# A change to a kernel

A Trainium2 kernel in raw Bass. Each change is traced through the code before it is run; then its result is given, and at the end why.

## The inputs

From the reference program:

~~~python
kernel_name = 'mk_decoder_postln_d1_seqx_r4_838ca9'
~~~

The reference program's inputs, by name, type and shape:

~~~text
x: float32 [2, 512, 1024]
ctx_4096: float32 [2, 1024, 1024]
L0_attn_in_proj_w: float32 [1024, 4096]
L0_attn_conv_w: float32 [2048, 4]
L0_attn_conv_b: float32 [2048]
L0_attn_x_proj_w: float32 [96, 2048]
L0_attn_dt_proj_w: float32 [2048, 64]
L0_attn_dt_bias: float32 [2048]
L0_attn_A_log: float32 [2048, 16]
L0_attn_D_param: float32 [2048]
L0_attn_out_proj_w: float32 [1024, 2048]
L0_attn_dt_ln_w: float32 [64]
L0_attn_B_ln_w: float32 [16]
L0_attn_C_ln_w: float32 [16]
L0_xattn_Wq: float32 [1536, 1024]
L0_xattn_Wk: float32 [384, 1024]
L0_xattn_Wv: float32 [384, 1024]
L0_xattn_Wo: float32 [1024, 1536]
L0_ffn_w1: float32 [3584, 1024]
L0_ffn_w1_scale: float32 [28, 8]
L0_ffn_w3: float32 [3584, 1024]
L0_ffn_w3_scale: float32 [28, 8]
L0_ffn_w2: float32 [1024, 3584]
L0_ffn_w2_scale: float32 [8, 28]
~~~

## The kernel

This version passes the check below. Parts that the changes do not touch are left out, as marked.

~~~python
from collections import namedtuple
from collections import namedtuple
from contextlib import ExitStack
import numpy as np
import concourse.bass as bass
from concourse import mybir
F32 = mybir.dt.float32
F32R = mybir.dt.float32r
ALU = mybir.AluOpType
ACT = mybir.ActivationFunctionType
AX_X = mybir.AxisListType.X
P = 128
B, L, H = 2, 512, 1024
TOK = B * L
HT = H // P
DIN, NS, R, KC = 2048, 16, 64, 4
IT = DIN // P
E = R + 2 * NS
ZN = IT - 2
CTX = 1024
NH, KV, HD = 16, 4, 96
G = NH // KV
S = CTX + L
ST = S // P
QT = L // P
FF = 3584
FT = FF // P
RMS_EPS, LN_EPS = 1e-6, 1e-5
BASE = 16640
TOP = 229344
LINE = 512
class Phase:
    def __init__(self, nc):
        self.nc, self.banks, self.sems = nc, ExitStack(), []
    def bank(self, name, shape):
        return self.banks.enter_context(self.nc.psum_tensor(name, shape, F32))
    def sem(self, name):
        self.sems.append(self.nc.alloc_semaphore(name))
        return self.sems[-1]
    def release(self):
        left = sorted(s.num for s in self.sems)
        while left:
            n = 1
            while n < len(left) and left[n] == left[0] + n:
                n += 1
            self.nc.sync.sem_clear(range(left[0], left[0] + n))
            left = left[n:]
        for s in self.sems:
            self.nc.release_semaphore(s)
        self.banks.close()
class Arena:
    def __init__(self, nc, phase, at=BASE):
        self.nc, self.phase, self.at = nc, phase, at
    def __call__(self, name, shape, dt=F32):
        size = 4
        for n in shape[1:]:
            size *= n
        size = (size + 31) // 32 * 32
        assert self.at + size <= TOP, (self.phase, name, self.at + size - TOP)
        t = self.nc.alloc_sbuf_tensor_at(f"{self.phase}_{name}", list(shape), dt, offset=self.at)
        self.at += size
        return t
    def align(self):
        self.at += (BASE - self.at) % LINE
# ... lines 65 to 71 stand in the diff
Projection = namedtuple("Projection", "sync scalar vector gpsimd tensor r_done dt_done")
Scan = namedtuple("Scan", "sync scalar vector gpsimd tensor load_parameters load_rows load_dt load_u load_xs product early")
class OutputSteps:
    AHEAD, ROUNDED = 2, 1
    def __init__(self, nc, res, d):
        def sem(n):
            return res.sem("step_" + n)
        self.nc, self.d = nc, d
        last = Arena(nc, "step", TOP - 4 * B * IT * L + 4 * 4 * 2 * L)
        self.a_hi, self.a_lo = ([last(f"{n}{s}", [P, L], F32R) for s in range(2)] for n in ("a_hi", "a_lo"))
        self.a, self.gate = ([last(f"{n}{s}", [P, L]) for s in range(2)] for n in ("a", "gate"))
        w0, w_hi0, w_lo0 = last("w0", [P, H]), last("w_hi0", [P, H], F32R), last("w_lo0", [P, H], F32R)
        self.w = [w0, last("w1", [P, H])]
        assert last.at <= TOP - 4 * B * IT * L + 4 * 4 * 2 * L + 4 * HT * TOK
        self.rest = last
        low = Arena(nc, "step", TOP - 4 * B * IT * L)
        self.wraw = [low("wraw0", [P, HT, KV * HD])]
        self.w_hi = [w_hi0, low("w_hi1", [P, H], F32R)]
        assert low.at <= TOP - 4 * B * IT * L + 4 * 4 * 2 * L
        self.wraw.append(last("wraw1", [P, HT, KV * HD]))
        self.w_lo = [w_lo0, last("w_lo1", [P, H], F32R)]
        self.a_ld = [sem(f"a_ld{s}") for s in range(2)]
        self.w_ld = [sem(f"w_ld{s}") for s in range(2)]
        self.silu_done, self.gated = sem("silu_done"), sem("gated")
        self.hi_done, self.lo_done, self.used = sem("hi_done"), sem("lo_done"), sem("used")
    def load(self, sp, n):
        s = n % 2
        if n >= 2:
            sp.wait_ge(self.lo_done, 2 * (n - 2) + 2)
        sp.dma_start(self.a[s][:], self.d["y"][IT + n]).then_inc(self.a_ld[s], 16)
        sp.dma_start(self.gate[s][:], self.d["z"][IT + n]).then_inc(self.a_ld[s], 16)
        sp.dma_start(self.w[s][:], self.d["w_out"][n]).then_inc(self.w_ld[s], 16)
    def silu(self, act, n):
        s = n % 2
        act.wait_ge(self.a_ld[s], 32 * (n // 2 + 1))
        self.nc.scalar.activation(self.gate[s][:], self.gate[s][:], ACT.Silu).then_inc(self.silu_done, 1)
    def product(self, pool, n):
        s = n % 2
        pool.wait_ge(self.silu_done, n + 1)
        self.nc.gpsimd.tensor_tensor(self.a[s][:], self.a[s][:], self.gate[s][:], ALU.mult).then_inc(self.gated, 1)
    def round(self, act, n):
        s = n % 2
        if n >= 2:
            act.wait_ge(self.used, n - 1)
        act.wait_ge(self.w_ld[s], 16 * (n // 2 + 1))
        self.nc.scalar.activation(self.w_hi[s][:], self.w[s][:], ACT.Copy).then_inc(self.hi_done, 1)
        act.wait_ge(self.gated, n + 1)
        self.nc.scalar.activation(self.a_hi[s][:], self.a[s][:], ACT.Copy).then_inc(self.hi_done, 1)
    def remainders(self, dve, n):
        s = n % 2
        dve.wait_ge(self.hi_done, 2 * n + 1)
        self.nc.vector.tensor_tensor(self.w_lo[s][:], self.w[s][:], f32(self.w_hi[s][:]), ALU.subtract).then_inc(self.lo_done, 1)
        dve.wait_ge(self.hi_done, 2 * n + 2)
        self.nc.vector.tensor_tensor(self.a_lo[s][:], self.a[s][:], f32(self.a_hi[s][:]), ALU.subtract).then_inc(self.lo_done, 1)
class FirstLoads:
    FROM, KT, KH = 112 * 1024, NH * HD // P, NH * HD // P // 2
    HEAD = B * NH - 6
    def __init__(self, nc, res):
        at = Arena(nc, "first", BASE + self.FROM)
        self.wo = at("wo", [P, self.KH, P])
        at = Arena(nc, "first", BASE + self.FROM + 4 * 2 * TOK)
        self.a = at("a", [P, self.KT, L])
        assert at.at <= BASE + self.FROM + 4 * HT * TOK
        at = Arena(nc, "first", BASE + self.FROM - 4 * self.KH * P)
        self.wo_next = at("wo_next", [P, self.KH, P])
        self.a_ld, self.wo_ld = res.sem("first_a_ld"), res.sem("first_wo_ld")
    def load(self, sp, d, attn):
        sp.dma_start(self.wo[:], d["w_o"][0]).then_inc(self.wo_ld, 16)
        sp.dma_start(self.wo_next[:], d["w_o"][1]).then_inc(self.wo_ld, 16)
        sp.dma_start(self.a[:], attn[:, :, 0].rearrange("i p l -> p i l")).then_inc(self.a_ld, 16)
def mamba_in(nc, res, d, ps_all, scan):
    sb = Arena(nc, "in")
    def sem(n):
        return res.sem("in_" + n)
    NT = 2 * IT - ZN
    ND = 4
    xc = nc.alloc_sbuf_tensor_at("xc", [P, B * IT, L], F32, offset=TOP - 4 * B * IT * L)
    x = sb("x", [P, HT, TOK])
    x_hi = sb("x_hi", [P, HT, TOK], F32R)
# ... lines 151 to 158 stand in the diff
    xpw = sb("xpw", [P, IT, E])
    xpw_hi = [sb(f"xpw_hi{s}", [P, E], F32R) for s in range(2)]
    xpw_lo = [sb(f"xpw_lo{s}", [P, E], F32R) for s in range(2)]
    cw = sb("cw", [P, IT, KC])
    cb = sb("cb", [P, IT])
    lnw = sb("lnw", [E, 1])
    eps = sb("eps", [E, 1])
    meanw = sb("meanw", [E, E])
    zero = sb("zero", [P, P], F32R)
    xc_hi = [sb(f"xc_hi{s}", [P, B, L], F32R) for s in range(2)]
    xc_lo = [sb(f"xc_lo{s}", [P, B, L], F32R) for s in range(2)]
    ssm, sq, rms = acc[0][0:E], acc[1][0:E], pre[0][0:E]
    bcn, dtr = acc[0][R:E], pre[1][0:R + 1]
    tail = Arena(nc, "in_tail")
    ee, ll, dd = ([tail(f"{n}{s}", [P, B, L]) for s in range(ND)] for n in ("ee", "ll", "dd"))
    uu = [tail(f"uu{s}", [P, B, L]) for s in range(2)]
    assert tail.at <= BASE + 8 * HT * TOK
    assert sb.at <= TOP - 4 * B * IT * L
    ps, ps_dt = [ps_all[:, 0:2], ps_all[:, 2:4]], [ps_all[:, 4:6], ps_all[:, 6:8]]
    ps_xp, ps_ms = ps_dt[0][0:E], ps_dt[1][0:E]
    ps_x, ps_t = [ps_dt[0], ps_dt[1], ps[0]], ps[1]
    x_ld = [sem(f"x_ld{k}") for k in range(HT)]
    w_ld = [sem(f"w_ld{s}") for s in range(2)]
    z_st = [sem(f"z_st{s}") for s in range(2)]
    xc_st = sem("xc_st")
    par_ld, bc_st = sem("par_ld"), sem("bc_st")
    x_hi_done, x_lo_done = sem("x_hi_done"), sem("x_lo_done")
    w_hi_done, w_lo_done = sem("w_hi_done"), sem("w_lo_done")
    init_done, zeroed = sem("init_done"), sem("zeroed")
    main_done, conv_step = sem("main_done"), sem("conv_step")
    left = sem("left")
    xc_done, xc_hi_done, xc_lo_done = sem("xc_done"), sem("xc_hi_done"), sem("xc_lo_done")
    xpw_hi_done, xpw_done, xproj_done = sem("xpw_hi_done"), sem("xpw_done"), sem("xproj_done")
    ssm_done, sq_done, ms_done = sem("ssm_done"), sem("sq_done"), sem("ms_done")
    rms_done, rr_done, n_done = sem("rms_done"), sem("rr_done"), sem("n_done")
    dtw_ld = sem("dtw_ld")
    dt_st = [sem(f"dt_st{s}") for s in range(ND)]
    u_st = [sem(f"u_st{s}") for s in range(2)]
    bc_done, one_set = sem("bc_done"), sem("one_set")
    dt_mm, abs_done, e_done, l_done = sem("dt_mm"), sem("abs_done"), sem("e_done"), sem("l_done")
    t_done, c_done, r_done, dt_done, u_done = sem("t_done"), sem("c_done"), sem("r_done"), sem("dt_done"), sem("u_done")
    XP_LAST = IT + 1
    xc4 = xc[:].rearrange("p (b i) l -> p b i l", b=B)
    z, dt, u, xc_out = (d[n].rearrange("(b i) p l -> i p b l", b=B) for n in ("z", "dt", "u", "xc"))
    def sync(sp):
        def next_w(m, s):
            sp.wait_ge(w_lo_done, m + 1)
            sp.dma_start(w[s][:], d["w_in"][m + 2]).then_inc(w_ld[s], 16)
        def store_gate(m, s):
            sp.wait_ge(left, m + 2)
            sp.dma_start(z[m - IT], xz[s][:, :, KC - 1:]).then_inc(z_st[s], 16)
        def store_conv(m):
            sp.wait_ge(xc_done, m + 1)
            sp.dma_start(xc_out[m], xc4[:, :, m, :]).then_inc(xc_st, 16)
        for s in range(2):
            sp.dma_start(w[s][:], d["w_in"][s]).then_inc(w_ld[s], 16)
            for k in range(4 * s, 4 * s + 4):
                sp.dma_start(x[:, k], d["x_t"][k]).then_inc(x_ld[k], 16)
        sp.dma_start(cw[:], d["conv_w"]).then_inc(par_ld, 16)
        sp.dma_start(cb[:], d["conv_b"]).then_inc(par_ld, 16)
        sp.dma_start(xpw[:], d["x_proj"]).then_inc(par_ld, 16)
        sp.dma_start(meanw[:], d["mean_w"]).then_inc(par_ld, 16)
        sp.dma_start(lnw[0:R], d["dt_ln"]).then_inc(par_ld, 16)
        sp.dma_start(lnw[R:R + NS], d["b_ln"]).then_inc(par_ld, 16)
        sp.dma_start(lnw[R + NS:E], d["c_ln"]).then_inc(par_ld, 16)
        next_w(0, 0)
        next_w(1, 1)
        scan.load_parameters(sp)
        with sp.Fori(1, IT // 2) as j:
            for s in range(2):
                store_conv(2 * j + s - 2)
                next_w(2 * j + s, s)
        sp.wait_ge(w_lo_done, NT)
        sp.dma_start(dtw[:], d["dt_w"]).then_inc(dtw_ld, 16)
        for s in range(2):
            store_conv(IT - 2 + s)
        for s in range(2):
            store_gate(IT + s, s)
        sp.wait_ge(bc_done, 1)
        sp.dma_start(d["bc"].rearrange("b r l -> r b l"), bcn).then_inc(bc_st, 16)
# ... lines 239 to 251 left out
    def scalar(act):
        def split_w(s, load):
            act.wait_ge(w_ld[s], load)
            nc.scalar.activation(w_hi[s][:], w[s][:], ACT.Copy).then_inc(w_hi_done, 1)
# ... lines 256 to 263 left out
        for k in range(HT):
            act.wait_ge(x_ld[k], 16)
            nc.scalar.activation(x_hi[:, k], x[:, k], ACT.Copy).then_inc(x_hi_done, 1)
# ... lines 267 to 314 left out
    def vector(dve):
        def split_w(s, n):
            dve.wait_ge(w_hi_done, n)
            nc.vector.tensor_tensor(w_lo[s][:], w[s][:], f32(w_hi[s][:]), ALU.subtract).then_inc(w_lo_done, 1)
# ... lines 319 to 327 left out
        for k in range(HT):
            dve.wait_ge(x_hi_done, k + 1)
            nc.vector.tensor_tensor(x_lo[:, k], x[:, k], f32(x_hi[:, k]), ALU.subtract).then_inc(x_lo_done, 1)
# ... lines 331 to 393 left out
    def tensor(pe):
        def main(m, s, between=None, at=0):
            pe.wait_ge(w_lo_done, m + 1)
            pe.wait_ge(left, m)
            for k in range(HT):
# ... lines 399 to 401 left out
                for b in range(B):
                    c = slice(b * L, (b + 1) * L)
                    last = three_passes(nc, ps[s][:, b], w_hi[s][:, k], w_lo[s][:, k], x_hi[:, k, c], x_lo[:, k, c],
# ... lines 405 to 415 left out
        for b in range(B):
            nc.tensor.matmul(ps_xp[:, b], zero[:, 0:E], x_hi[:, 0, 0:L], start=True, stop=False)
# ... lines 418 to 442 left out
def mamba_scan(nc, res, d, ps_all, steps):
# ... lines 444 to 460 left out
    for c in range(1, NCH):
        k, v, z = ([(kind, n * c - (kind == "z") * 2 + i, step) for i in range(n)]
                   for kind, n, step in (("k", KF, 8), ("v", CV, 8), ("z", 2, 4)))
        PLAN.append([k[0], v[0], z[0], k[1], v[1], z[1], k[2]])
    PLAN.append([("z", q, 4) for q in range(ZN, NZ)])
    PLAN.append([("o", m, 4 if m < 4 else 6) for m in range(HT)])
# ... lines 467 to 479 left out
    def at(k):
        return Arena(nc, "scan", BASE + 1024 * k)
    late = TOP - 4 * B * IT * L
    wk, wv = at(0)("wk", [P, HT, KW]), at(12)("wv", [P, HT, KW])
    cx = [at(24)("cx0", [P, HT, TOKS]), Arena(nc, "scan", at(112).at + 64)("cx1", [P, HT, TOKS])]
    ya = at(0)("ya", [P, IT, L])
    zs = Arena(nc, "scan", at(112).at + 64)("zs", [P, GN, L])
# ... lines 487 to 494 left out
    dbx_at = Arena(nc, "scan", at(96).at + 64)
    dbx = [dbx_at(f"dbx{s}", [P, 2 * L]) for s in range(SL)]
    par = Arena(nc, "scan", late - 6 * 1024)
# ... lines 498 to 502 left out
    last = Arena(nc, "scan", late)
# ... lines 504 to 999 left out
def project_norm_qkv(nc, res, d, ps, heads, steps):
    sb = Arena(nc, "mid")
# ... lines 1002 to 1017 left out
    o = Arena(nc, "mid_o", sb.at - 4 * HT * P * 4)("o", [P, HT, L])
# ... lines 1019 to 1029 left out
    sb.at = high
    sb.align()
# ... lines 1032 to 1284 left out
    def tensor(pe):
        def step(n):
            s, k = n % 2, n
            pe.wait_ge(steps.lo_done, 2 * n + 2)
            for m in range(HT):
                c = slice(m * P, (m + 1) * P)
                last = three_passes(nc, ps[:, m], steps.w_hi[s][:, c], steps.w_lo[s][:, c], steps.a_hi[s][:], steps.a_lo[s][:], k == 0, k == KT - 1)
# ... lines 1292 to 1372 left out
def attention(nc, res, d, ps, attn, ahead):
# ... lines 1374 to 1382 left out
    early = Arena(nc, "at", BASE + 4 * HT * TOK)
# ... lines 1384 to 1389 left out
    early.align()
    low = Arena(nc, "at")
# ... lines 1392 to 1397 left out
    on = [early(f"on{s}", [HD, L]) for s in range(2)]
    late = Arena(nc, "at", TOP - 4 * 4 * HT * L + 1024).align()
# ... lines 1400 to 1467 left out
    def split_kv(act, w, part):
        s = w % 2
        if part < 3:
            c = slice(part * L, (part + 1) * L)
            act.wait_ge(k_ld, 16 * (w + 1))
            nc.scalar.activation(k_hi[s][0:HD, c], k[:, c], ACT.Copy).then_inc(k_hi_done, 1)
        else:
            c = slice((part - 3) * ST // 3, (part - 2) * ST // 3)
# ... lines 1476 to 1485 left out
    def round_first(act):
        act.wait_ge(set_done, SET)
        for part in range(3):
            split_kv(act, 0, part)
        round_queries(act, 0)
        for part in range(3, 6):
            split_kv(act, 0, part)
# ... lines 1493 to 1623 left out
        last.then_inc(t_mm, 1)
    def tensor(pe, banks_free):
        def scores(hd, t):
            s, e = hd // G % 2, hd % NQ
            n = ST * hd + t
            if n >= 2:
                pe.wait_ge(exp_done, n - 1)
            c = slice(t * P, (t + 1) * P)
            nc.tensor.matmul(ps_s[t % 2], k_hi[s][:, c], q_hi[e][:], start=True, stop=False)
            nc.tensor.matmul(ps_s[t % 2], k_hi[s][:, c], q_lo[e][:], start=False, stop=False)
            nc.tensor.matmul(ps_s[t % 2], k_lo[s][:, c], q_hi[e][:], start=False, stop=True).then_inc(s_mm, 1)
        def values(n):
            hd, t = divmod(n, ST)
            pe.wait_ge(p_lo_done, n + 1)
            if t == 0:
                pe.wait_ge(v_lo_done, hd // G + 1)
                if hd >= 2:
                    pe.wait_ge(on_done, 3 * (hd - 1))
            s = hd // G % 2
            three_passes(nc, ps_o[hd % 2], v_hi[s][:, t], v_lo[s][:, t], p_hi[t % NSL][:], p_lo[t % NSL][:],
                         t == 0, t == ST - 1).then_inc(pv_mm, 1)
        for hd in range(NHD):
            w, g = divmod(hd, G)
            pe.wait_ge(row_done, hd + 1)
            pe.wait_ge(q_lo_done, hd + 1)
            if g == 0:
                pe.wait_ge(k_lo_done, w + 1)
            for t in range(ST):
                if hd == 0:
                    banks_free(t)
                scores(hd, t)
                if ST * hd + t >= LAG:
                    values(ST * hd + t - LAG)
                if t in MAX_AT and hd + 1 < NHD:
                    maximum(pe, hd + 1, MAX_AT.index(t))
                if t == 10 and hd + 1 < NHD:
                    transposes(pe, hd + 1)
        for n in range(ST * NHD - LAG, ST * NHD):
            values(n)
    return Heads(sync, scalar, vector, gpsimd, tensor, load_first, set_first, round_first, split_first, row, reduce_max,
                 maximum, transposes, last_store, all_stored, scores_done, exponentials_done, remainders_done,
                 values_done, last_reciprocals, last_divide, divided)
def heads_and_feed_forward(nc, res, d, steps, carried, attn, out, ahead):
    ps = res.bank("heads_ps", [P, 8, L])[:]
    heads, forward = attention(nc, res, d, ps, attn, ahead), None
    early = Phase(nc)
    first = project_norm_qkv(nc, early, d, ps, heads, steps)
    with nc.Block() as block:
        @block.sync
        def _(sp):
            nonlocal forward
            first.sync(sp)
            heads.sync(sp, lambda: (early.release(), carried.release()))
            forward = attention_out_feed_forward(nc, res, d, ps, heads, attn, out, ahead)
            forward.sync(sp)
        @block.scalar
        def _(act):
            first.scalar(act)
            heads.scalar(act)
            forward.scalar(act)
        @block.vector
        def _(dve):
            first.vector(dve)
            heads.vector(dve)
            forward.vector(dve)
        @block.gpsimd
        def _(pool):
            first.gpsimd(pool)
            heads.gpsimd(pool)
            forward.gpsimd(pool)
        @block.tensor
        def _(pe):
            first.tensor(pe)
            heads.tensor(pe, lambda t: first.banks_free(pe, t))
            forward.tensor(pe)
def attention_out_feed_forward(nc, res, d, ps, heads, attn, out, ahead):
    KT = NH * HD // P
    KH = KT // 2
    NLB = 2 * HT
    HK = HT // 2
# ... lines 1704 to 1709 stand in the diff
    attn_at = Arena(nc, "ff_attn", sb.at)
    a_hi, a_lo = zip(*((attn_at(f"a_hi{b}", [P, KT, L], F32R), attn_at(f"a_lo{b}", [P, KT, L], F32R)) for b in range(B)))
    x_hi, x_lo, x_at = [None] * NM, [None] * NM, [0] * NM
    for q in (0, 5, 1, 2, 3, 4, 6):
        x_at[q] = sb.at
        x_hi[q], x_lo[q] = sb(f"x_hi{q}", [P, HK, L], F32R), sb(f"x_lo{q}", [P, HK, L], F32R)
    assert attn_at.at <= x_at[6]
    norm_at = Arena(nc, "ff_norm", x_at[6])
    sq = [norm_at(f"sq{s}", [P, 1, L]) for s in range(2)]
    sq1_at = Arena(nc, "ff_sq1", x_at[4])
    sq1 = [sq1_at(f"sq{m}", [P, 1, L]) for m in range(HT)]
    assert sq1_at.at <= x_at[6]
    std, rstd = ([norm_at(f"{n}{b}", [P, 1, L]) for b in range(B)] for n in ("std", "rstd"))
    mean_w, eps = norm_at("mean_w", [P, P]), norm_at("eps", [P, 2])
    assert norm_at.at <= BASE + ahead.FROM - 4 * KH * P
    wo = [None, ahead.wo_next]
    assert BASE + ahead.FROM == sb.at
    hs_at = Arena(nc, "ff_hs", x_at[0])
    hs_hi, hs_lo = zip(*((hs_at(f"hi{s}", [P, L], F32R), hs_at(f"lo{s}", [P, L], F32R)) for s in range(NX)))
    assert hs_at.at <= x_at[5]
    y_at = Arena(nc, "ff_sum", x_at[1])
    y2 = y_at("y", [P, HT, TOK])
    assert y_at.at <= x_at[3]
    sq_last = Arena(nc, "ff_sq", x_at[3])("sq_last", [P, HT, L])
    end_at = Arena(nc, "ff_end", x_at[6])
    sq2 = [end_at(f"sq{s}", [P, L]) for s in range(2)]
    total, total_sq, rstd2 = ([end_at(f"{n}{b}", [P, L]) for b in range(B)] for n in ("total", "total_sq", "rstd"))
    assert end_at.at <= sb.at
    act_at = Arena(nc, "ff_act", sb.at)
    hb, tt = ([act_at(f"{n}{i}", [P, L]) for i in range(4)] for n in ("h", "t"))
    w2 = act_at("w2", [P, 2, H])
    v = [act_at(f"v{i}", [P, L]) for i in range(4)]
    y = sb("y", [P, HT, TOK])
    assert act_at.at <= sb.at and sb.at <= TOP - 4 * 4 * HT * L + 1024
    a_raw = [ahead.a, Arena(nc, "ff_raw", sb.at)("a_raw", [P, KT, L])]
# ... lines 1745 to 1753 stand in the diff
    wo_hi, wo_lo = ([wo_at(f"wo_{part}{s}", [P, KH, P], F32R) for s in range(2)] for part in ("hi", "lo"))
    assert wo_at.at <= sb.at
    down_at = Arena(nc, "ff_down", sb.at)
    raw = [sb(f"raw{s}", [P, 2, HT, P]) for s in range(2)]
    ar, hr = ([down_at(f"{n}{s}", [P, L]) for s in range(NX)] for n in ("ar", "hr"))
    assert down_at.at <= sb.at
    scales = [sb(f"scale{n}", [P, FT * HT]) for n in range(3)]
    mean_w2, eps2 = sb("mean_w2", [P, P]), sb("eps2", [P, 2])
    ps_o = [ps[:, s] for s in range(2)]
    def norm(name, b, **how):
        return Norm(nc, res, name, y[:, :, b * L:(b + 1) * L], mean_w, eps, sq, std[b], rstd[b], ps[:, 4:5], ps[:, 5:6], **how)
    ln_x = [norm("ao0", 0, summed=True)]
    ln_x.append(norm("ao1", 1, like=ln_x[0], squares_of=sq1))
    def bank_s(h):
        return ps[:, 6 + h % 2].rearrange("p (k m) -> p k m", k=HK)
    order = [(0, 0), (0, 5), (1, 0), (1, 5)] + [(h, q) for q in (1, 2, 3) for h in range(2)] + [(0, 4), (0, 6), (1, 4), (1, 6)]
    RING = (2, 3, 0, 1, 4, 5)
    banks = [RING[n] for n in (0, 1, 2, 3, 4, 5, 0, 2, 0, 2, 1, 0, 3, 1)]
    first = len(order)
    order += [(h, q) for h in range(2, 2 * NJ) for q in range(NM)]
    NP = len(order)
    banks += [RING[n % 6] for n in range(first, NP)]
    at = {hq: n for n, hq in enumerate(order)}
    sums = [sum(q in (1, 2, 3, 4) for _, q in order[:n + 1]) for n in range(NP)]
    ND = NM * NJ
    pieces = [(q, k) for q in (0, 5, 1, 2, 3, 4, 6) for k in range(HK)]
    piece = {qk: n for n, qk in enumerate(pieces)}
    sets = ((0, 1, 2, 6), (3, 4, 5, 7))
    def raw_wo(n):
        return wo[n % 2] if n else ahead.wo
    def x_block(q, k):
        half, b = {0: (0, 0), 1: (0, 0), 2: (0, 0), 3: (1, 1), 4: (0, 1), 5: (1, 0), 6: (1, 0)}[q]
        return y[:, HK * half + k, b * L:(b + 1) * L]
    def bank(h, q):
        return ps[:, banks[at[h, q]]]
    def kept_p0(h):
        return u3 if h == 1 else p0
    def scaled(h, q):
        return 4 * h + {0: 1, 5: 2}.get(q, 4)
    def left(h, q):
        e, c = {0: (0, 0), 5: (0, 1), 6: (1, 1)}.get(q, (None, None))
        return bank_s(h) if e is None else raw[h % 2][:, e, HK * c:HK * (c + 1)]
    a_ld = [sem(f"a_ld{i}") for i in range(KT // 2)]
    wo_ld = [sem(f"wo_ld{s}") for s in range(2)]
    v_ld = [sem(f"v_ld{i}") for i in range(HK)]
    a_hi_done, a_lo_done = sem("a_hi_done"), sem("a_lo_done")
    wo_hi_done, wo_lo_done, wo_used = sem("wo_hi_done"), sem("wo_lo_done"), sem("wo_used")
    v_done, sc_ld = sem("v_done"), sem("sc_ld")
    x_hi_done, x_lo_done, xt_done = sem("x_hi_done"), sem("x_lo_done"), sem("xt_done")
    x_st = [sem(f"x_st{i}") for i in range(3)]
    raw_ld = [sem(f"raw_ld{s}") for s in range(2)]
    ws_done, s_done, w_hi_done, w_lo_done, mm = sem("ws_done"), sem("s_done"), sem("w_hi_done"), sem("w_lo_done"), sem("mm")
    p0_done, u2_done, u3_done, u4_done = sem("p0_done"), sem("u2_done"), sem("u3_done"), sem("u4_done")
    c11_done, c12_done, c21_done, c22_done = sem("c11_done"), sem("c12_done"), sem("c21_done"), sem("c22_done")
    sg11_done, sg12_done, sg21_done, sg22_done = sem("sg11_done"), sem("sg12_done"), sem("sg21_done"), sem("sg22_done")
    h11_done, h12_done, h21_done, h22_done = sem("h11_done"), sem("h12_done"), sem("h21_done"), sem("h22_done")
    t_done, h_st, t_st = sem("t_done"), sem("h_st"), sem("t_st")
    w2_ld, w2s_done, v_sum, ac_st = sem("w2_ld"), sem("w2s_done"), sem("v_sum"), sem("ac_st")
    ar_ld, hr_ld = ([sem(f"{n}_ld{s}") for s in range(NX)] for n in ("ar", "hr"))
    hs_hi_done, hs_lo_done = sem("hs_hi_done"), sem("hs_lo_done")
    y_ld, last_mm = sem("y_ld"), sem("last_mm")
    du_done, y11_done, y12_done, y21_done, y22_done = (sem(n) for n in ("du_done", "y11_done", "y12_done", "y21_done", "y22_done"))
    const2 = sem("const2")
    tot_done, mean_done, cen_done, sq_done, sq_used = ([sem(f"{n}{b}") for b in range(B)]
                                                       for n in ("tot_done", "mean_done", "cen_done", "sq_done", "sq_used"))
    var_done, std_done, rstd_done, out_done = ([sem(f"{n}{b}") for b in range(B)]
                                               for n in ("var_done", "std_done", "rstd_done", "out_done"))
    out_st = sem("out_st")
    out_pool, first_st = sem("out_pool"), sem("first_st")
    halves = [slice(i * L // 2, (i + 1) * L // 2) for i in range(2)]
    mean_bank, var_bank = (sets[1][2], sets[1][0]), (sets[1][3], sets[1][1])
    def y_tile(m, b):
        return y2[:, m, b * L:(b + 1) * L]
    def sync(sp):
        def load_a(b, pair):
            c = slice(2 * pair, 2 * pair + 2)
            sp.dma_start(a_raw[b][:, c], attn[c, :, b].rearrange("i p l -> p i l")).then_inc(a_ld[pair], 16)
        def load_v(i):
            c = slice(2 * i, 2 * i + 2)
            sp.dma_start(y[:, c], d["x1"][c].rearrange("m p t -> p m t")).then_inc(v_ld[i], 16)
# ... lines 1834 to 1951 left out
    def scalar(act):
# ... lines 1953 to 1966 left out
        def round_x(q, wait, ks=range(HK)):
            for k in ks:
                wait(q, k)
                nc.scalar.activation(x_hi[q][:, k], x_block(q, k), ACT.Copy).then_inc(x_hi_done, 1)
# ... lines 1971 to 1975 left out
        def round_w(n):
# ... lines 1977 to 1987 left out
            nc.scalar.activation(w_hi[n % NW][:], left(h, q), ACT.Copy).then_inc(w_hi_done, 1)
# ... lines 1989 to 2005 left out
        def round_down(n):
            act.wait_ge(ar_ld[n % NX], 16 * (n // NX + 1))
            act.wait_ge(mm, NP + n - NW + 1)
            nc.scalar.activation(w_hi[(NP + n) % NW][:].rearrange("p k m -> p (k m)"), ar[n % NX][:],
# ... lines 2010 to 2119 left out
    def vector(dve):
# ... lines 2121 to 2133 left out
        def rest_x(q):
            for k in range(HK):
                dve.wait_ge(x_hi_done, piece[q, k] + 1)
                nc.vector.tensor_tensor(x_lo[q][:, k], x_block(q, k), f32(x_hi[q][:, k]), ALU.subtract).then_inc(x_lo_done, 1)
# ... lines 2138 to 2156 left out
        def rest_w(n):
            h, q = order[n]
            dve.wait_ge(w_hi_done, n + 1)
            nc.vector.tensor_tensor(w_lo[n % NW][:], left(h, q), f32(w_hi[n % NW][:]), ALU.subtract).then_inc(w_lo_done, 1)
# ... lines 2161 to 2196 left out
        def rest_down(n):
            dve.wait_ge(w_hi_done, NP + n + 1)
            s = (NP + n) % NW
            nc.vector.tensor_tensor(w_lo[s][:].rearrange("p k m -> p (k m)"), ar[n % NX][:],
                                    f32(w_hi[s][:]).rearrange("p k m -> p (k m)"), ALU.subtract).then_inc(w_lo_done, 1)
# ... lines 2202 to 2467 left out
    def tensor(pe):
# ... lines 2469 to 2492 left out
        def product(n):
# ... lines 2494 to 2496 left out
            for k in range(HK):
                if h < 2:
                    pe.wait_ge(x_lo_done, piece[q, k] + 1)
                last = three_passes(nc, bank(h, q), w_hi[n % NW][:, k], w_lo[n % NW][:, k], x_hi[q][:, k], x_lo[q][:, k],
# ... lines 2501 to 2504 left out
        def down(n, i):
            r, k = divmod(n, NJ)
            return three_passes(nc, ps[:, sets[r % 2][i]], w_hi[(NP + n) % NW][:, i], w_lo[(NP + n) % NW][:, i],
# ... lines 2508 to 2632 left out
~~~

## The check

Each version is built for the chip and then run in the instruction-level simulator with its race detector on. The run must end, and the outputs must be finite and agree with the reference within bounds. A version can fail by a data race, a semaphore race, a deadlock, NaN or inf, wrong values, a read of memory that it has not written, or a refusal by the build. The simulator fills memory that was never written with NaN and refuses most reads of bytes that still belong to an earlier tile.

## Change 1, to the kernel above

~~~diff
--- before.py
+++ after.py
@@ -65,7 +65,10 @@
         return self
 def f32(ap):
     return ap.bitcast(F32)
+def back(ap):
+    return ap[:, ::-1]
 def three_passes(nc, out, w_hi, w_lo, x_hi, x_lo, start, stop):
+    out, x_hi, x_lo = back(out), back(x_hi), back(x_lo)
     nc.tensor.matmul(out, w_hi, x_hi, start=start, stop=False)
     nc.tensor.matmul(out, w_hi, x_lo, start=False, stop=False)
     return nc.tensor.matmul(out, w_lo, x_hi, start=False, stop=stop)
@@ -151,8 +154,13 @@
     x_lo = Arena(nc, "in")("x_lo", [P, HT, TOK], F32R)
     dtw = Arena(nc, "in_dtw", sb.at)("dtw", [R + 1, IT, P])
     w = [sb(f"w{s}", [P, HT, P]) for s in range(2)]
-    w_hi = [sb(f"w_hi{s}", [P, HT, P], F32R) for s in range(2)]
-    w_lo = [sb(f"w_lo{s}", [P, HT, P], F32R) for s in range(2)]
+    w_hi, w_lo = [], []
+    for s in range(2):
+        sb.align()
+        for part, name, by in ((w_hi, "w_hi", (16, 4)[s]), (w_lo, "w_lo", (48, 8)[s])):
+            wide = sb(f"{name}{s}", [P, HT * P + 16], F32R)
+            part.append(wide[:, by // 4:by // 4 + HT * P].rearrange("p (k m) -> p k m", m=P))
+            sb.align()
     xz = [sb(f"xz{s}", [P, B, L + KC - 1]) for s in range(2)]
     acc = [sb(f"acc{s}", [P, B, L]) for s in range(2)]
     pre = [sb(f"pre{s}", [P, B, L]) for s in range(2)]
@@ -1704,6 +1712,7 @@
     NJ = FT // 2
     NM = 7
     NW, NX = 8, 4
+    STEP = 32
     sb = Arena(nc, "ff")
     def sem(n):
         return res.sem("ff_" + n)
@@ -1745,9 +1754,12 @@
     w_hi, w_lo = [], []
     for s in range(NW):
         if s == NW - 1:
-            wo_at = Arena(nc, "ff_wo", sb.at)
+            wo_at = Arena(nc, "ff_wo", sb.at).align()
         w_hi.append(sb(f"w_hi{s}", [P, HK, P], F32R))
+        sb.at += STEP
         w_lo.append(sb(f"w_lo{s}", [P, HK, P], F32R))
+        sb.at += STEP
+    sb.align()
     p0, u3 = sb("p0", [P, L]), sb("u3", [P, L])
     u2, u4 = ([sb(f"{n}{s}", [P, L]) for s in range(2)] for n in ("u2", "u4"))
     wo[0] = wo_at("wo0", [P, KH, P])
~~~

### Trace

1. The diff, hunk by hunk.
   - `back(ap)` returns `ap[:, ::-1]`. `three_passes` applies it to `out`, `x_hi` and `x_lo`, so every caller's PSUM output and moving operand is walked backwards.
   - In `mamba_in`, each `w_hi[s]`, `w_lo[s]` becomes a window in a wider tensor `[P, HT*P+16]`, at byte 16, 4, 48 or 8, with `sb.align()` around it. Everything after it in the `in` arena moves.
   - `STEP = 32` is added in `attention_out_feed_forward`.
   - There, `wo_at` starts aligned, 32 bytes follow each `w_hi{s}` and `w_lo{s}`, and an align follows the loop. `p0`, `u3`, `u2`, `u4`, `raw`, `scales` and later tensors move.

2. Does `.align()` return an arena? The context line at 65 is `return self`, and the passing code already uses `Arena(...).align()` for `late`. That question closes.

3. Does the reversal mix columns? In `main`, out is `ps[s][:, b]`, shape [128, 512], and moving is `x_hi[:, k, c]`, also [128, 512]. Stationary `w_hi[s][:, k]` is untouched. Stream position j takes moving column 511-j and writes output column 511-j in each of the three passes, so every product lands in its old column. The output still covers one 2 KiB bank, and its start element 511 lies in the same bank, so by the Trainium skill's page on PSUM the cleared zero region is unchanged. For `ps_xp`, the zero matmul runs forward with start=True and later passes run backward over the same columns; the bits are per column, so direction does not matter. Partitions stay in dim 0 with step one row. The Trainium skill names a step of -1 as unit for VectorE and gives no ban for TensorE. Values close here; builder acceptance leaves a small doubt.

4. Are the windows in bounds and aligned? The largest offset is 48//4 = 12, and 12+1024 = 1036 <= 1040. All offsets are multiples of 4 bytes, matching the 4-byte element. The ScalarE round and the VectorE remainder write the whole window `[:]`, and the matmul reads `[:, k]` of the same view. No unwritten padding is read by these lines.

5. Where do the moved `in` buffers end? In bytes:
   - `x`, `x_hi`: 16640 + 32768 + 32768 = 82176; `x_lo` is at BASE in its own arena.
   - `w`: +8192 = 90368. 90368-16640 = 73728 = 144*512, already aligned. `dtw` (8192 bytes) still covers exactly `w0`, `w1`.
   - Each wide tensor is 4160 bytes, aligned up to 4608. Four make 18432, so 108800. The old four took 16384, giving 106752: a shift of 2048.
   - `xz`: 2*4128, giving 117056. `acc`: 125248. `pre`: 133440.
   - `xpw`: 6144, giving 139584. `xpw_hi`, `xpw_lo`: 4*384, giving 141120.
   - `cw` 256, `cb` 64, `lnw` 32, `eps` 32, `meanw` 384, `zero` 512: 142400.
   - `xc_hi`: 8192, giving 150592. `xc_lo`: `xc_lo0` 150592..154688, `xc_lo1` 154688..158784.
   The assert asks for sb.at <= 229344 - 65536 = 163808. 158784 meets it, so the build goes on.

6. Does anything live below 163808 while `mamba_in` runs, outside this arena? `par = Arena(nc, "scan", late - 6 * 1024)` with `late = TOP - 4 * B * IT * L` = 163808 puts `par` at 157664. The old arena ended at 158784-2048 = 156736, leaving 928 bytes free. The new one ends 1120 bytes above the start of `par`. The `in` assert tests only `late`, so no printed check catches it. `xc_lo1` now covers 157664..158784, the first bytes handed out by `par`.

7. Are both alive together? `sync` of `mamba_in` calls `scan.load_parameters(sp)` straight after `next_w(1, 1)`, before the loop `sp.Fori(1, IT // 2)`. These DMAs are issued after waits on `w_lo_done` 1 and 2, near the start. `xc_lo[1]` holds the remainders of odd conv tiles, for tiles 1, 3, up to 15, and the x projection reads it. The DVE therefore writes bytes 2976..4095 of that tile (columns 744..1023 of the flattened B by L) on up to eight trips while the parameters are supposed to sit there until the scan. The declarations of the parameter tensors (lines 498 to 502) are omitted; an arena bumps from its start, so the first of them begins at 157664.

8. Is there an order between the DMA write and the first DVE write of `xc_lo1`? The printed parameter waits of `mamba_in` use `par_ld`, which counts `cw` through `lnw`, and the scan loads are issued through the scan's own function. The later `next_w` increments `w_ld`. The DMA page of the Trainium skill states that completion is not FIFO per issuing engine: a later `k = 1` DMA's semaphore reaching 16 says nothing about an earlier `k = 16` DMA's other 15 engines. In any case a DVE write of `xc_lo1` that is not behind a later weight load is not ordered after the parameter DMA's write. In the other direction, the DVE's later writes to these bytes replace parameters that the scan reads. The first conflict is two unordered writers in SBUF; wrong parameters would follow.

9. The feed-forward arena, which is tight. `x_hi`/`x_lo` 114688, `y` 32768: offset 147456. Weights 16*2048 + 16*32 = 33280, aligned. `p0`, `u3`, `u2`, `u4`: 12288, giving 193024. `raw` 16384, `scales` 2688, `mean_w2` 512, `eps2` 32: 212640. Plus 16640 is 229280 <= 229344, 64 bytes to spare. `a_raw[1]` takes 24576 bytes from 147456; slot 5 now ends at 24960, so it touches only slots 0 to 5 as before.

10. `wo_at`: slot 7 starts at 14*2080 = 29120, aligned to 29184. Five tensors of 3072 end at 44544; the region to the end of `u4` ends at 45568, so its assert holds. `wo0` 29184..32256 and `wo_hi0` 32256..35328 meet slot 7, and `wo_hi0` ends where `p0` (33280..35328) ends, as before. This place closes.

11. Weighing: the reversal, the windows and the feed-forward layout hold. The 2048-byte shift pushes `xc_lo1` into the scan parameters, which are loaded early. The forecast is a reported race between the parameter DMA and the DVE writes of `xc_lo1`, ahead of the damaged values in the scan.

Verdict before the run: it fails with a data race (chance of passing: 7 in 100).

### Result

The version failed with a data race.

~~~text
RaceCondition: Single-core race (core 0)
WRITE(scan_a_exp_92) without proper synchronization with prior op READ(in_xc_lo1_140) which is PE instruction #55, but this WRITE is only synchronized with PE instructions through #0. The current op is SDMA packets on HWDGE queue of SP (qSPDynamicHW) engines 0,1,2,3,4,5,6,7,8,9,10,11,12,13,14,15 (#19 on engine 0).
Prior Instruction I-5447 :  PE Matmult out=[dt.float32@mamba_ps_set+3071:[[4096, 96], [-1, 512]]] in=[dt.float32r@in_xc_lo1_140_set+1023:[[1024, 128], [-1, 512]], dt.float32r@in_xpw_hi1_128_set:[[96, 128], [1, 96]]] start_tensor_calc=False stop_tensor_calc=False tile_size=(128, 128) tile_position=(0, 0) 
Current Instruction I-179 :  SP DMACopy out=[dt.float32@scan_a_exp_92_set:[[256, 128], [1, 256]]] in=[dt.float32@in_a_log_set:[[256, 128], [1, 256]]] queue=qSPDynamicHW mode=Copy oob_is_err=True cce_op=AluOpType.bypass single_packet=False ant_dge_precooked=True  update:S[scan_par_ld]+=16
~~~

## Trying a fix

Steps 6 to 8 found it: the SP load of `scan_a_exp` (I-179) overwrites `xc_lo1`, whose reader here is PE matmul I-5447. The repair must end `in` by 157664; swapping the wide weights with `xc_hi`/`xc_lo` and dropping `align` leaves `xz` through `zero` unmoved.

~~~diff
--- before.py
+++ after.py
@@ -155,11 +155,6 @@
     dtw = Arena(nc, "in_dtw", sb.at)("dtw", [R + 1, IT, P])
     w = [sb(f"w{s}", [P, HT, P]) for s in range(2)]
-    w_hi, w_lo = [], []
-    for s in range(2):
-        sb.align()
-        for part, name, by in ((w_hi, "w_hi", (16, 4)[s]), (w_lo, "w_lo", (48, 8)[s])):
-            wide = sb(f"{name}{s}", [P, HT * P + 16], F32R)
-            part.append(wide[:, by // 4:by // 4 + HT * P].rearrange("p (k m) -> p k m", m=P))
-            sb.align()
+    xc_hi = [sb(f"xc_hi{s}", [P, B, L], F32R) for s in range(2)]
+    xc_lo = [sb(f"xc_lo{s}", [P, B, L], F32R) for s in range(2)]
     xz = [sb(f"xz{s}", [P, B, L + KC - 1]) for s in range(2)]
     acc = [sb(f"acc{s}", [P, B, L]) for s in range(2)]
@@ -174,6 +169,9 @@
     meanw = sb("meanw", [E, E])
     zero = sb("zero", [P, P], F32R)
-    xc_hi = [sb(f"xc_hi{s}", [P, B, L], F32R) for s in range(2)]
-    xc_lo = [sb(f"xc_lo{s}", [P, B, L], F32R) for s in range(2)]
+    w_hi, w_lo = [], []
+    for s in range(2):
+        for part, name, by in ((w_hi, "w_hi", (16, 4)[s]), (w_lo, "w_lo", (48, 8)[s])):
+            wide = sb(f"{name}{s}", [P, HT * P + 16], F32R)
+            part.append(wide[:, by // 4:by // 4 + HT * P].rearrange("p (k m) -> p k m", m=P))
     ssm, sq, rms = acc[0][0:E], acc[1][0:E], pre[0][0:E]
     bcn, dtr = acc[0][R:E], pre[1][0:R + 1]
@@ -182,5 +180,5 @@
     uu = [tail(f"uu{s}", [P, B, L]) for s in range(2)]
     assert tail.at <= BASE + 8 * HT * TOK
-    assert sb.at <= TOP - 4 * B * IT * L
+    assert sb.at <= TOP - 4 * B * IT * L - 6 * 1024
     ps, ps_dt = [ps_all[:, 0:2], ps_all[:, 2:4]], [ps_all[:, 4:6], ps_all[:, 6:8]]
     ps_xp, ps_ms = ps_dt[0][0:E], ps_dt[1][0:E]
~~~

The four `xc` tiles fill 90368 to 106752 exactly, `zero` ends at 140352, and four tensors of 4160 bytes end at 156992, 672 below `par`. Each start is a multiple of 64, so offsets 16, 48, 4 and 8 remain. The risk is a left-out scan buffer that reuses either swapped region too early, or a feed-forward buffer moved by 512 bytes over a live attention tile; both look ordered or unlikely. Chance of passing: 72 in 100.

The patched version passed the check.

The run confirms that with `in` ending at 156992 the check reports no race; the patched version was not run on a chip. The patch cures the overlap. It keeps the byte offsets 16, 4, 48 and 8 but gives up the 512-byte line starts of the wide tensors. The forecast's "both look ordered or unlikely" was a guess at left-out lines. No run tested the swap with `xc_hi`/`xc_lo` or the tighter assert alone. By the byte count, dropping the `align` calls is what ends `in` at 156992, with or without the swap; the swap alone, with the `align` calls kept, would end at 158976, above `par`. "The repair must end `in` by 157664" is too strict: a wait that orders the parameter loads after the last use of `xc_lo1` would also meet the rule.

## Why change 1 failed

Buffers placed at fixed offsets must be disjoint, or every two conflicting accesses to their shared bytes (at least one a write) must be ordered. The rule comes from the code and the message. Before the change `xc_lo1` ended 928 bytes below the start of `par`, so the two were disjoint. The message shows that no wait orders this load after the PE read, and the printed assert on `sb.at` left those parameters out.

A chip would be harmed too (not run): an unordered DMA can replace remainders that PE still needs, and later writes of `xc_lo1` can replace parameters before the scan.

The trace in hindsight. Steps 5 to 7 decided it; their totals recount correctly.

Step 8, "The first conflict is two unordered writers in SBUF", does not match the report: the message pairs the DMA write with a PE read. Step 11 repeats this with "the DVE writes of `xc_lo1`". Step 8 also says "The printed parameter waits of `mamba_in` use `par_ld`"; only its increments are printed.

Placing parameters at the start of `par`, and the use of odd tiles, rested on left-out lines; the message confirms a parameter tensor and the PE reader. Step 3's doubt about the builder is settled: the message shows a matmul with step -1, and the patched version keeps them. It also keeps the feed-forward layout of steps 9 and 10.

To carry over. When padding or alignment shifts a bump-allocated arena, compare its new range with every fixed-offset arena whose tensors are in use while its own are, not only with the bound in its own assert. Where two ranges meet, look for an order between all conflicting accesses to the shared bytes.
